# A change to a kernel

A Trainium2 kernel in Tile for eight cores. Each change is traced through the code before it is run; then its result is given, and at the end why.

## The inputs

From the reference program:

~~~python
kernel_name = 'mk_xattn_ffn_d1_seqx_r8_7290b5'
~~~

The reference program's inputs, by name, type and shape, before any split over the cores:

~~~text
x: bfloat16 [64, 64, 128]
ctx_1024: bfloat16 [64, 64, 128]
L0_xattn_ln_g: bfloat16 [128]
L0_xattn_ln_b: bfloat16 [128]
L0_xattn_cln_g: bfloat16 [128]
L0_xattn_cln_b: bfloat16 [128]
L0_xattn_Wq: bfloat16 [128, 1024]
L0_xattn_Wkv: bfloat16 [128, 128]
L0_xattn_Wo: bfloat16 [1024, 128]
L0_xattn_Wff1: bfloat16 [128, 1024]
L0_xattn_Wff2: bfloat16 [512, 128]
L0_ffn_ln1_g: bfloat16 [128]
L0_ffn_ln1_b: bfloat16 [128]
L0_ffn_ln2_g: bfloat16 [128]
L0_ffn_ln2_b: bfloat16 [128]
L0_ffn_wq: bfloat16 [128, 128]
L0_ffn_bq: bfloat16 [128]
L0_ffn_wk: bfloat16 [128, 128]
L0_ffn_bk: bfloat16 [128]
L0_ffn_wv: bfloat16 [128, 128]
L0_ffn_bv: bfloat16 [128]
L0_ffn_wo: bfloat16 [128, 128]
L0_ffn_bo: bfloat16 [128]
L0_ffn_gate_w: bfloat16 [128, 8]
L0_ffn_gate_b: bfloat16 [8]
L0_ffn_w1: bfloat16 [8, 128, 512]
L0_ffn_b1: bfloat16 [8, 512]
L0_ffn_w2: bfloat16 [8, 512, 128]
L0_ffn_b2: bfloat16 [8, 128]
~~~

## The kernel

This version passes the check below. Parts that the changes do not touch are left out, as marked.

~~~python
import numpy as np
from concourse import bass, mybir
F32 = mybir.dt.float32
BF16 = mybir.dt.bfloat16
ACTF = mybir.ActivationFunctionType
ALU = mybir.AluOpType
AX = mybir.AxisListType
EPS = 1e-5
ET = mybir.EngineType
MAN = {ET.PE, ET.Activation, ET.DVE, ET.Pool}
ENGS = (ET.PE, ET.Activation, ET.DVE, ET.Pool, ET.SP)
SH = ("core_a", "core_b", "hbm")
def _rearr(a, pat, sizes):
    def parse(t):
        groups, cur = [], None
        for tok in t.replace("(", " ( ").replace(")", " ) ").split():
            if tok == "(":
                cur = []
            elif tok == ")":
                groups.append(cur)
                cur = None
            elif cur is None:
# ... lines 23 to 41 left out
    for g in right:
# ... lines 43 to 45 left out
        out.append(n)
    return a.reshape(out)
class Buf:
    def __init__(self, make, shape, dtype, tag=None):
        self.make, self.real, self.shape, self.dtype, self.tag = make, None, shape, dtype, tag
        self.free = int(np.prod(shape[1:]))
        self.writer = np.full((4, self.free), -1, dtype=np.int32)
        self.readers = []
        self.users = set()
        if tag is None:
            self.real = make()
    def tile(self):
        if self.real is None:
            self.real = self.make()
        return self.real
    def __getitem__(self, key):
        idx = np.arange(self.free).reshape([1] + list(self.shape[1:]))
        return View(self, (), idx, 0, self.shape[0])[key]
class View:
    def __init__(self, buf, ops, idx, p0, p1):
        self.buf, self.ops, self.idx, self.p0, self.p1 = buf, ops, idx, p0, p1
    def __getitem__(self, key):
        k = key if isinstance(key, tuple) else (key,)
        f, p0, p1 = k[0], self.p0, self.p1
        if f.start is not None or f.stop is not None:
            p0, p1 = self.p0 + (f.start or 0), (self.p0 + f.stop if f.stop is not None else p1)
        return View(self.buf, self.ops + (("__getitem__", (key,), {}),), self.idx[(slice(None),) + k[1:]], p0, p1)
    def rearrange(self, pat, **kw):
        return View(self.buf, self.ops + (("rearrange", (pat,), kw),), _rearr(self.idx, pat, kw), self.p0, self.p1)
    def unsqueeze(self, d):
        return View(self.buf, self.ops + (("unsqueeze", (d,), {}),), np.expand_dims(self.idx, d), self.p0, self.p1)
    def broadcast_to(self, shape):
        return View(self.buf, self.ops + (("broadcast_to", (shape,), {}),),
                    np.broadcast_to(self.idx, [1] + list(shape[1:])), self.p0, self.p1)
    def ap(self):
        a = self.buf.tile()
        for name, args, kw in self.ops:
            a = getattr(a, name)(*args, **kw)
        return a
    def mask(self):
        m = np.zeros((4, self.buf.free), dtype=bool)
        m[self.p0 // 32:(self.p1 + 31) // 32, self.idx.reshape(-1)] = True
        return m
    def n(self):
        return int(np.prod(self.idx.shape))
def raw(x):
    return x.ap() if isinstance(x, View) else x
class Op:
    __slots__ = ("eng", "fn", "dur", "deps", "done", "mode", "bufs", "bias", "t0", "cols", "conc", "grp", "n")
class Recorder:
    LAT, SAME, phase = {"PE": 0.2, "ACT": 0.19, "DVE": 0.17, "Pool": 0.1}, {"PE": 0.0, "ACT": 0.1, "DVE": 0.12, "Pool": 0.1}, 8.6
    def __init__(self, slots):
        self.log, self.slots, self.ops, self.direct, self.bias, self.ndma, self.tdma = [], slots, [], True, 0.0, 0, 0.0
        self.issued, self.t0, self.cyc, self.grp = 0, 0.0, 0.0007, 0
    def note(self, op, reads, writes):
        i = len(self.ops)
        self.ops.append(op)
        op.t0, op.grp = self.t0, self.grp
        op.deps, op.bufs = set(), set()
        for v in reads:
            m, b = v.mask(), v.buf
            op.deps.update(int(w) for w in np.unique(b.writer[m]) if w >= 0)
            b.readers.append((i, m))
            op.bufs.add(b)
        for v in writes:
            m, b = v.mask(), v.buf
            op.deps.update(int(w) for w in np.unique(b.writer[m]) if w >= 0)
            keep = []
            for r, rm in b.readers:
                if r != i and (rm & m).any():
                    op.deps.add(r)
                    rm = rm & ~m
                    if not rm.any():
                        continue
                keep.append((r, rm))
            b.readers = keep
            b.writer[m] = i
            op.bufs.add(b)
        op.deps.discard(i)
        for b in op.bufs:
            b.users.add(i)
        return i
    def dma(self, eng, out, in_):
        nbytes = out.n() * (out.p1 - out.p0) * 2
        self.ndma += 1
        self.tdma = max(self.tdma, 1.9 + 0.36 * self.ndma) + nbytes / 345e3 + 0.02
        op = Op()
        op.eng, op.fn, op.dur, op.done, op.mode, op.bias = "DMA", None, 0.0, self.tdma, None, 0.0
        self.note(op, [], [out])
        eng.dma_start(out=out.ap(), in_=in_)
    def call(self, eng, dur, reads, fn):
        op = Op()
        op.eng, op.fn, op.dur, op.done, op.mode, op.bias = eng, fn, dur, None, None, self.bias
        self.note(op, reads, [])
    def add(self, eng, real, meth, args, kw):
        def fn():
            getattr(real, meth)(*[raw(a) for a in args], **{k: raw(v) for k, v in kw.items()})
        views = [v for v in list(args) + list(kw.values()) if isinstance(v, View)]
        out = kw["out"] if "out" in kw else args[0]
        reads = [v for v in views if v is not out]
        op = Op()
# ... lines 147 to 150 left out
        if eng == "PE":
            n = out.n()
            rhs = kw["rhs"] if "rhs" in kw else args[1]
            k, m = rhs.p1 - rhs.p0, out.p1 - out.p0
            op.conc = 1.0
            if 16 < k <= 32:
                op.conc, op.mode = 2.2, "q"
            elif m == 64 and n <= 512:
                op.conc, op.mode = 3.6, "h"
            op.cols = n * k / 128
            op.dur = max(self.cyc * 54, self.cyc * n) / op.conc
            op.n = n
        elif eng == "DVE":
            x = 1
            if bf and meth in ("tensor_scalar", "tensor_copy"):
                x = 2 if psum else 4
            elif bf and not psum and meth == "tensor_tensor":
                x = 2
            op.dur = n / 960.0 / x + 0.068 + 0.06 * (sum(isinstance(kw.get(a), View) for a in ("scalar1", "scalar2")))
            if meth == "reciprocal":
                op.dur = 0.065 + 0.00625 * n
        elif eng == "ACT":
            op.dur = n / 1200.0 + (0.052 if psum else 0.093) + 0.09 * (sum(isinstance(kw.get(a), View) for a in ("scale", "bias")))
        else:
            op.dur = 0.35 + 0.16 * n if kw.get("op") == ALU.pow else 0.12 + n * (2.1e-3 if meth == "tensor_tensor" else 0.95e-3)
        self.note(op, reads, [out])
        if self.direct:
            op.done = 0.0
            fn()
    def flush(self, t0=0.0, trials=1500, limit=1.3):
        ops, first = self.ops, self.issued
        macro, of = [], {}
        lastpe = None
        for i in range(first, len(ops)):
            o = ops[i]
            if o.done is not None:
                continue
            if o.eng == "PE" and lastpe is not None:
                m = macro[lastpe]
                tgt = [b for b in o.bufs if b.tag is not None and i in b.users and any(u == m[-1] for u in b.users)]
                seen = set().union(*(ops[j].bufs for j in range(m[-1] + 1, i))) if m[-1] + 1 < i else set()
                if tgt and not (seen & set(tgt)) and sum(ops[j].dur for j in m) + o.dur < limit and ops[m[0]].mode == o.mode:
                    m.append(i)
                    of[i] = lastpe
                    continue
            macro.append([i])
# ... lines 197 to 201 left out
        succ = [set() for _ in range(n)]
        dur = [sum(ops[j].dur for j in m) for m in macro]
        ready0 = [t0] * n
        for a, m in enumerate(macro):
            for j in m:
                ready0[a] = max(ready0[a], ops[j].t0)
                for d in ops[j].deps:
                    if d in of:
                        if of[d] != a:
                            preds[a].add(of[d])
                            succ[of[d]].add(a)
                    elif ops[d].done is not None:
                        ready0[a] = max(ready0[a], ops[d].done)
        eng = [ops[m[0]].eng for m in macro]
        path = [0.0] * n
        for a in reversed(range(n)):
            path[a] = dur[a] + max([path[x] + (self.SAME if eng[x] == eng[a] else self.LAT)[eng[a]] for x in succ[a]], default=0.0)
        psum = [[b for b in {b for j in m for b in ops[j].bufs} if b.tag is not None] for m in macro]
        uses = {}
        for a in range(n):
            for b in psum[a]:
                uses[b] = uses.get(b, 0) + 1
        pe = [[(ops[j].n, ops[j].conc, ops[j].cols) for j in m] if eng[a] == "PE" else None for a, m in enumerate(macro)]
        modes = [ops[m[0]].mode or "f" for m in macro]
        grp = [ops[m[0]].grp for m in macro]
        info = (n, eng, dur, preds, succ, ready0, psum, uses, pe, modes, t0)
        rng = np.random.default_rng(11)
        best = None
        for trial in range(trials):
# ... lines 231 to 233 left out
            if trial:
                hold = {0: rng.uniform(0, 1), 1: 0.0, 2: rng.uniform(0, 1)}
                bias = {0: 0.0, 1: rng.uniform(0, 25), 2: rng.uniform(0, 14)}
                if best is not None and trial > trials // 2:
                    bias = {g: v + rng.normal(0, 1.0) for g, v in best[2].items()}
                    noise = best[3] + rng.normal(0, 0.4, n)
                    hold = {g: v * rng.uniform(0.8, 1.2) for g, v in best[4].items()}
                elif trial % 2:
                    noise = rng.normal(0, 1.0, n)
            prio = [path[a] + bias[grp[a]] + noise[a] for a in range(n)]
            res = self.place(info, prio, [hold[grp[a]] * dur[a] for a in range(n)])
            if res is None or (best is not None and res[0] > best[0] + 1.0):
                continue
# ... lines 247 to 257 left out
        self.issued = len(ops)
        return best[0]
    CASES = ((8.6, 3250, 1.0), (7.5, 3400, 1.05), (9.7, 3100, 1.1), (6.4, 3400, 1.0))
    def replay(self, info, order, after, phase, warm, factor):
        n, eng, dur, preds, succ, ready0, psum, uses, pe, modes, t0 = info
        lat = {e: v * factor for e, v in self.LAT.items()}
        same = self.SAME
        free = {"PE": t0, "ACT": t0, "DVE": t0, "Pool": t0}
        fin, cols, streak, mode, TICK = {}, {}, {}, "f", 3.413
        for _, a, _ in sorted(order):
            e = eng[a]
            st = max(free[e], ready0[a])
            for p in preds[a]:
                st = max(st, fin[p] + (same if eng[p] == e else lat)[e])
            for p in after.get(a, ()):
                st = max(st, fin[p] + lat[e])
            d = dur[a]
            if e == "PE":
                if modes[a] != mode:
# ... lines 277 to 279 left out
                if k not in streak:
                    streak[k] = streak.get(k - 1, 0) + 1 if cols.get(k - 1, 0.0) >= warm else 0
                r = 1 / 1200.0 if streak[k] == 0 else (1 / 2400.0 if streak[k] == 1 else 1 / 1950.0)
                d = 0.0
                for nn, cc, cw in pe[a]:
                    d += max(0.026, nn * r / cc)
                    kk = int((st + d + phase) / TICK)
                    cols[kk] = cols.get(kk, 0.0) + cw
            fin[a] = free[e] = st + d
        return max(fin.values())
    def place(self, info, prio, wait):
        n, eng, dur, preds, succ, ready0, psum, uses, pe, modes, t0 = info
        lat, same = self.LAT, self.SAME
        free = {"PE": t0, "ACT": t0, "DVE": t0, "Pool": t0}
        pool = {t: [(t0, -1)] * k for t, k in self.slots.items()}
        after = {}
        held, left = set(), dict(uses)
# ... lines 297 to 304 left out
        TICK = 3.413
        while len(order) < n:
            best = None
            for e, c in avail.items():
                f = free[e]
                pick = None
# ... lines 311 to 349 left out
            for b in psum[a]:
                if b not in held:
                    held.add(b)
                    p = pool[b.tag].pop(0)[1]
                    if p >= 0:
# ... lines 355 to 360 left out
            for x in succ[a]:
# ... lines 362 to 365 left out
                if npred[x] == 0:
                    avail[eng[x]].append(x)
        return end, order, after
class Eng:
    def __init__(self, rec, name, real):
        self._rec, self._name, self._real = rec, name, real
    def __getattr__(self, meth):
        return lambda *a, **k: self._rec.add(self._name, self._real, meth, a, k)
def input_shard_spec():
    return {"x": (SH, None, None), "ctx_1024": (SH, None, None)}
def kernel(tc, ins, outs):
    nc = tc.nc
    rec = Recorder({"mm": 8})
    V, S, G, T = Eng(rec, "DVE", nc.vector), Eng(rec, "ACT", nc.scalar), Eng(rec, "Pool", nc.gpsimd), Eng(rec, "PE", nc.tensor)
    out = outs[0]
    I = lambda n: ins["L0_" + n]
# ... lines 382 to 385 left out
    ):
        class cp:
            @staticmethod
            def tile(shape, dtype, name):
                return Buf(lambda: sb.tile(shape, dtype, name=name), shape, dtype)
        class rp:
            count = 0
            @staticmethod
            def tile(shape, dtype, name, tag=None, bufs=2):
                if rec.direct:
                    return Buf(lambda: rot.tile(shape, dtype, name=name, tag=tag or name, bufs=bufs), shape, dtype)
                rp.count += 1
                return cp.tile(shape, dtype, f"{name}_{rp.count}")
        wp = cp
        def ps(name, shape=(128, 512), dtype=F32, tag="mm", bufs=2):
            tag = "mm"
            return Buf(lambda: pp.tile(list(shape), dtype, name=name, tag=tag, bufs=rec.slots[tag]), shape, dtype, tag)
        ident = cp.tile([128, 128], BF16, name="ident")
        G.memset(ident[:], 1.0)
        G.affine_select(out=ident[:], in_=ident[:], pattern=[[-1, 128]], compare_op=ALU.is_equal,
                        fill=0.0, base=0, channel_multiplier=1)
        shift = cp.tile([128, 1], F32, name="shift")
        G.memset(shift[:], -32.0)
        onesc = cp.tile([128, 1], BF16, name="onesc")
        G.memset(onesc[:], 1.0)
        mhalf = cp.tile([128, 8], F32, name="mhalf")
        G.memset(mhalf[:], -0.5)
        xs = cp.tile([128, 4, 128], BF16, name="xs")
        cs = cp.tile([128, 4, 128], BF16, name="cs")
# ... lines 415 to 418 left out
        VA = ["xattn_ln_g", "xattn_ln_b", "xattn_cln_g", "xattn_cln_b"]
        VB = ["ffn_ln1_g", "ffn_ln1_b", "ffn_ln2_g", "ffn_ln2_b", "ffn_bq", "ffn_bk", "ffn_bv"]
        vra = cp.tile([4, 128], BF16, name="vra")
# ... lines 422 to 425 left out
        wkv = cp.tile([128, 128], BF16, name="wkv")
        rec.dma(nc.sync, wkv[:], I("xattn_Wkv")[:, :])
        wq1 = cp.tile([128, 1024], BF16, name="wq1")
        rec.dma(nc.sync, wq1[:], I("xattn_Wq")[:, :])
        wf1 = cp.tile([128, 1024], BF16, name="wf1")
        rec.dma(nc.sync, wf1[:], I("xattn_Wff1")[:, :])
        wo1 = cp.tile([128, 8, 128], BF16, name="wo1")
        rec.dma(nc.sync, wo1[:], I("xattn_Wo").rearrange("(c p) n -> p c n", p=128))
        wf2r = cp.tile([128, 4, 128], BF16, name="wf2r")
        rec.dma(nc.sync, wf2r[:], I("xattn_Wff2").rearrange("(p c) n -> p c n", c=4))
        wq2 = cp.tile([128, 128], BF16, name="wq2")
        wk2 = cp.tile([128, 128], BF16, name="wk2")
        wv2 = cp.tile([128, 128], BF16, name="wv2")
        wo2 = cp.tile([128, 128], BF16, name="wo2")
# ... lines 440 to 443 left out
        vrb = cp.tile([7, 128], BF16, name="vrb")
        for i, n in enumerate(VB):
            rec.dma(nc.sync, vrb[i:i + 1, :], I(n).rearrange("(o d) -> o d", o=1))
        bo_r = cp.tile([1, 128], BF16, name="bo_r")
        rec.dma(nc.sync, bo_r[:], I("ffn_bo").rearrange("(o d) -> o d", o=1))
        b1p = cp.tile([128, 512], BF16, name="b1p")
        b2p = cp.tile([128, 128], BF16, name="b2p")
        ohp = cp.tile([128, 512], BF16, name="ohp")
# ... lines 452 to 455 left out
        gb_r = cp.tile([1, 8], BF16, name="gb_r")
        rec.dma(nc.sync, gb_r[:], I("ffn_gate_b").rearrange("(o d) -> o d", o=1))
        gw = cp.tile([128, 8], BF16, name="gw")
        rec.dma(nc.sync, gw[:], I("ffn_gate_w")[:, :])
        w1 = cp.tile([128, 8, 512], BF16, name="w1")
        w2 = cp.tile([128, 8, 4, 128], BF16, name="w2")
        rec.dma(nc.sync, w1[:], I("ffn_w1").rearrange("e d f -> d e f"))
        rec.dma(nc.sync, w2[:], I("ffn_w2").rearrange("e (p c) h -> p e c h", c=4))
        ones1 = cp.tile([1, 128], BF16, name="ones1")
        V.memset(ones1[:], 1.0)
        v1bd = cp.tile([128, 4, 2, 65], BF16, name="v1bd")
        V.memset(v1bd[:], 0.0)
        for b2 in range(2):
            V.memset(v1bd[b2 * 64:(b2 + 1) * 64, :, b2, 64:65], 1.0)
        def vec_cols(rows, names, dst):
            vps = ps("vps", (128, 8), BF16)
            n = len(names)
            T.transpose(vps[:, 0:n], rows[:], ident[0:n, 0:n])
            V.tensor_copy(out=dst[:], in_=vps[:, 0:n])
            return {nm: dst[:, i:i + 1] for i, nm in enumerate(names)}
        def ln_stats(src, hf, name):
            st = rp.tile([128, 2, 6], F32, name="st_" + name, tag="lnst" + str(hf))
            mv = rp.tile([128, 2, 2], F32, name="mv_" + name, tag="lnmv" + str(hf))
            for k in range(2):
                V.bn_stats(out=st[:, k, :], in_=src[:, hf * 2 + k, :])
            for k in range(2):
                V.bn_aggr(out=mv[:, k, :], in_=st[:, k, :])
            return mv
        def rpow(items, hf, name):
            n = len(items)
            w = rp.tile([128, 2 * n], F32, name="w_" + name, tag=f"lnw{name}{hf}")
            r = rp.tile([128, 2 * n], F32, name="r_" + name, tag=f"lnr{name}{hf}")
            for i, (mv, a, b) in enumerate(items):
                V.tensor_scalar(out=w[:, 2 * i:2 * i + 2], in0=mv[:, :, 1], scalar1=a, scalar2=b, op0=ALU.mult, op1=ALU.add)
            G.tensor_tensor(out=r[:], in0=w[:], in1=mhalf[:, 0:2 * n], op=ALU.pow)
            return [r[:, 2 * i:2 * i + 2] for i in range(n)]
        def normalize(dst, src, hf, mv, r):
            for k in range(2):
                V.tensor_scalar(out=dst[:, hf * 2 + k, :], in0=src[:, hf * 2 + k, :], scalar1=mv[:, k, 0:1], scalar2=r[:, k:k + 1],
                                op0=ALU.subtract, op1=ALU.mult)
        def transpose2(src, hf, name):
            tp = ps("tp_" + name, (128, 2, 128), BF16)
            for k in range(2):
                T.transpose(tp[:, k, :], src[:, hf * 2 + k, :], ident[:])
            return tp[:].rearrange("p k t -> p (k t)")
        def hs(hf):
            return slice(hf * 256, hf * 256 + 256)
        zx = wp.tile([128, 4, 128], BF16, name="zx")
        zc = wp.tile([128, 4, 128], BF16, name="zc")
        xnT = wp.tile([128, 512], BF16, name="xnT")
        cnT = wp.tile([128, 512], BF16, name="cnT")
        vca = cp.tile([128, 4], F32, name="vca")
        wkk = cp.tile([128, 2, 64], BF16, name="wkk")
        col = {}
        def s_ln0(hf):
            mvx = ln_stats(xs, hf, "x")
            mvc = ln_stats(cs, hf, "c")
            rx, rc = rpow([(mvx, 1.0 + EPS, EPS * EPS), (mvc, 1.0, EPS)], hf, "x")
            yield
            if hf == 0:
                col.update(vec_cols(vra, VA, vca))
            normalize(zx, xs, hf, mvx, rx)
            normalize(zc, cs, hf, mvc, rc)
            tpx = transpose2(zx, hf, "x")
            V.tensor_scalar(out=xnT[:, hs(hf)], in0=tpx, scalar1=col["xattn_ln_g"],
                            scalar2=col["xattn_ln_b"], op0=ALU.mult, op1=ALU.add)
            tpc = transpose2(zc, hf, "c")
            S.activation(out=cnT[:, hs(hf)], in_=tpc, func=ACTF.Identity,
                         scale=col["xattn_cln_g"], bias=col["xattn_cln_b"])
            if hf == 0:
                V.tensor_copy(out=wkk[:], in_=wkv[:, 0:64].unsqueeze(1).broadcast_to([128, 2, 64]))
            yield
        KT = wp.tile([128, 512], BF16, name="KT")
        QT = wp.tile([128, 8, 512], BF16, name="QT")
        def s_qkv1(hf):
            kps = ps("kps", (128, 256))
            T.matmul(kps[:], lhsT=wkk[:].rearrange("p a d -> p (a d)"), rhs=cnT[:, hs(hf)], start=True, stop=True)
            S.activation(out=KT[:, hs(hf)], in_=kps[:], func=ACTF.Copy, scale=0.125)
            vp = ps("vp1", (128, 2, 64))
            for k in range(2):
# ... lines 536 to 541 left out
            for j in range(4):
                q = ps("qps", (128, 2, 256), tag="mm" if j % 2 else "st")
                for a in range(2):
                    hp = j * 2 + a
                    T.matmul(q[:, a, :], lhsT=wq1[:, hp * 128:(hp + 1) * 128], rhs=xnT[:, hs(hf)], start=True, stop=True)
                (V.tensor_copy if j == 3 else S.copy)(out=QT[:, j * 2:j * 2 + 2, hs(hf)], in_=q[:])
                yield 0.6
        OT = wp.tile([128, 4, 8, 128], BF16, name="OT")
        PT = wp.tile([128, 4, 2, 512], BF16, name="PT")
        def s_st1(p):
            for hh in range(2):
                h0 = hh * 64
                st = ps("st", tag="st", bufs=2)
                for b2 in range(2):
                    t0 = p * 128 + b2 * 64
                    T.matmul(st[b2 * 64:b2 * 64 + 64, :], lhsT=KT[h0:h0 + 64, t0:t0 + 64],
                             rhs=QT[h0:h0 + 64, :, t0:t0 + 64], start=True, stop=True)
                S.activation(out=PT[:, p, hh, :], in_=st[:], func=ACTF.Exp)
                yield 1.0
        def s_st1_safe(p):
            for hh in range(2):
# ... lines 563 to 569 left out
                mx = rp.tile([128, 8], F32, name="mx")
                V.tensor_reduce(out=mx[:], in_=st[:], axis=AX.X, op=ALU.max)
                sm = rp.tile([128, 8, 64], F32, name="sm")
                V.tensor_tensor(out=sm[:], in0=st[:], in1=mx[:].unsqueeze(2).broadcast_to([128, 8, 64]), op=ALU.subtract)
                pe = rp.tile([128, 8, 64], BF16, name="pe")
                S.activation(out=pe[:], in_=sm[:], func=ACTF.Exp)
# ... lines 576 to 582 left out
        rc1 = [wp.tile([128, 2, 2, 2, 4], F32, name=f"rc1_{h}") for h in range(2)]
        rc2 = [wp.tile([128, 2, 16], F32, name=f"rc2_{h}") for h in range(2)]
        def s_av1(p, q):
            On = rp.tile([128, 2, 2, 2, 64], BF16, name="On", bufs=4)
            Ons[p, q] = On
            rec = rc1[p // 2][:, p % 2, q]
            for h4 in range(2):
# ... lines 590 to 595 left out
                V.tensor_tensor(out=On[:, h4].rearrange("p b h d -> p (b h) d"), in0=ovv[:, :, 0:64],
                                in1=rec[:, h4].unsqueeze(2).broadcast_to([128, 4, 64]), op=ALU.mult)
            yield 0.9
        Ons = {}
        def s_tr1(p, q):
            On = Ons[p, q]
            tp = ps("tpo", (128, 2, 2, 2, 64), BF16)
            for j in range(4):
                T.transpose(tp[:, j // 2, :, j % 2, :], On[:, j // 2, j % 2].rearrange("p h d -> p (h d)"), ident[:])
            S.copy(out=OT[:, p, 4 * q:4 * q + 4].rearrange("p h t -> p (h t)"), in_=tp[:].rearrange("p a c b i -> p (a c b i)"))
            yield 0.5
        def s_attn1(p):
            yield from s_av1(p, 0)
            yield from s_av1(p, 1)
            yield from s_tr1(p, 0)
            yield from s_tr1(p, 1)
        uT = wp.tile([128, 4, 512], BF16, name="uT")
        wf1v = wf1[:].rearrange("p (a f c) -> p a c f", a=2, c=4)
        def s_ffn(hf, j):
            gp, hps = ps("gp", (128, 2, 256))[:, :], ps("hps", (128, 2, 256))[:, :]
            for a in range(2):
                T.matmul(gp[:, a, :], lhsT=wf1v[:, 1, 2 * j + a], rhs=xnT[:, hs(hf)], start=True, stop=True)
            for a in range(2):
                T.matmul(hps[:, a, :], lhsT=wf1v[:, 0, 2 * j + a], rhs=xnT[:, hs(hf)], start=True, stop=True)
            th = rp.tile([128, 2, 256], BF16, name="th")
            S.activation(out=th[:], in_=gp, func=ACTF.Tanh, scale=0.5)
            u1 = rp.tile([128, 2, 256], BF16, name="u1")
            V.scalar_tensor_tensor(out=u1[:], in0=th[:], scalar=1.0, in1=gp, op0=ALU.add, op1=ALU.mult)
            V.tensor_tensor(out=uT[:, 2 * j:2 * j + 2, hs(hf)], in0=u1[:], in1=hps, op=ALU.mult)
            yield 1.2
        x1 = wp.tile([128, 4, 128], F32, name="x1")
        def s_out1(hf):
            h2 = slice(hf * 2, hf * 2 + 2)
            xo = ps("xo", (128, 2, 128))
            for k in range(2):
                p = hf * 2 + k
                for c in range(4):
                    T.matmul(xo[:, k, :], lhsT=uT[:, c, p * 128:(p + 1) * 128], rhs=wf2[:, c, :], start=(c == 0), stop=False)
                for hp in range(8):
                    T.matmul(xo[:, k, :], lhsT=OT[:, p, hp, :], rhs=wo1[:, hp, :], start=False, stop=(hp == 7))
            V.tensor_tensor(out=x1[:, h2], in0=xo[:], in1=xs[:, h2], op=ALU.add)
            yield 1.2
        z1 = wp.tile([128, 4, 128], BF16, name="z1")
        xp = wp.tile([128, 4, 128], F32, name="xp")
        hnT = wp.tile([128, 512], BF16, name="hnT")
        def s_ln1(hf):
            h2 = slice(hf * 2, hf * 2 + 2)
            mv1 = ln_stats(x1, hf, "x1")
            yield 1.2
            (r2,) = rpow([(mv1, 1.0 + EPS, EPS * EPS)], hf, "x1")
            (r1,) = rpow([(mv1, 1.0, EPS)], hf, "x1b")
            normalize(z1, x1, hf, mv1, r2)
            yield 1.8
            tph = transpose2(z1, hf, "h")
            V.tensor_scalar(out=hnT[:, hs(hf)], in0=tph, scalar1=col["ffn_ln1_g"],
                            scalar2=col["ffn_ln1_b"], op0=ALU.mult, op1=ALU.add)
            normalize(xp, x1, hf, mv1, r1)
            G.tensor_tensor(out=xp[:, h2], in0=xp[:, h2], in1=cbc[:].unsqueeze(1).broadcast_to([128, 2, 128]), op=ALU.add)
            yield 1.0
        Qb = wp.tile([128, 512], BF16, name="Qb")
        Kb = wp.tile([128, 512], BF16, name="Kb")
        Qx = wp.tile([128, 4, 512], BF16, name="Qx")
        Kx = wp.tile([128, 4, 512], BF16, name="Kx")
        def s_qkv2(hf, safe=False):
            k2 = ps("k2", (128, 256))
            T.matmul(k2[:], lhsT=wk2[:], rhs=hnT[:, hs(hf)], start=True, stop=True)
            S.activation(out=Kb[:, hs(hf)], in_=k2[:], func=ACTF.Identity, bias=col["ffn_bk"])
            yield 0.6
            q2 = ps("q2", (128, 256))
            T.matmul(q2[:], lhsT=wq2[:], rhs=hnT[:, hs(hf)], start=True, stop=True)
            for m in range(4):
                if m < 2:
                    V.tensor_scalar(out=Qx[:, m, hs(hf)], in0=q2[:], scalar1=msk4s[:, m:m + 1], scalar2=bqm[:, m:m + 1], op0=ALU.mult, op1=ALU.add)
                else:
                    S.activation(out=Qx[:, m, hs(hf)], in_=q2[:], func=ACTF.Identity, scale=msk4s[:, m:m + 1], bias=bqm[:, m:m + 1])
            if safe:
                V.tensor_scalar(out=Qb[:, hs(hf)], in0=q2[:], scalar1=col["ffn_bq"], scalar2=8 ** -0.5, op0=ALU.add, op1=ALU.mult)
            yield 1.2
            v2 = ps("v2", (128, 2, 128))
            for k in range(2):
                t0 = hf * 256 + k * 128
                T.matmul(v2[:, k, :], lhsT=hnT[:, t0:t0 + 128], rhs=wv2[:], start=True, stop=True)
            for b2 in range(2):
                sl = slice(b2 * 64, b2 * 64 + 64)
                S.copy(out=v2bd[sl, hf * 2:hf * 2 + 2, :, b2, 0:16], in_=v2[sl, :, :].rearrange("p k (h c) -> p k h c", c=16))
            yield 0.5
        PT2 = wp.tile([128, 4, 2, 2, 4, 64], BF16, name="PT2")
        On2 = wp.tile([128, 4, 128], BF16, name="On2")
        OT2 = wp.tile([128, 4, 2, 64], BF16, name="OT2")
        def s_max2(hf):
            V.tensor_tensor(out=Kx[:, :, hs(hf)], in0=Kb[:, hs(hf)].unsqueeze(1).broadcast_to([128, 4, 256]), in1=mskx[:], op=ALU.mult)
            mmh = mm2[hf][:].rearrange("p (g a m) -> p g a m", g=4, m=4)
            for g in range(4):
# ... lines 689 to 699 left out
            D2 = rp.tile([128, 2, 4, 64], BF16, name="D2")
            V.tensor_tensor(out=D2[:], in0=mt[:].rearrange("p (b i) -> p b i", b=2).unsqueeze(2).broadcast_to([128, 2, 4, 64]),
                            in1=nd2[:].unsqueeze(1).broadcast_to([128, 2, 4, 64]), op=ALU.mult)
            D2s[hf] = D2
            yield 1.0
        D2s = {}
        def s_exp2(hf, safe=False):
# ... lines 707 to 723 left out
        x2 = wp.tile([128, 4, 128], F32, name="x2")
        res = wp.tile([128, 4, 128], F32, name="res")
        def s_av2(hf):
            h2 = slice(hf * 2, hf * 2 + 2)
            rec2 = rc2[hf]
            for pl in range(2):
# ... lines 730 to 736 left out
                for hh in range(2):
                    sl = slice(hh * 64, hh * 64 + 64)
                    V.tensor_tensor(out=On2[sl, p].rearrange("p (g d) -> p g d", d=8), in0=ov2[sl, :, hh * 8:hh * 8 + 8],
                                    in1=rec2[sl, pl].unsqueeze(2).broadcast_to([64, 16, 8]), op=ALU.mult)
            yield 1.6
            tp2 = ps("tp2", (128, 2, 128), BF16)
# ... lines 743 to 747 left out
            for k in range(2):
                for b2 in range(2):
                    for hh in range(2):
                        T.matmul(ao[b2 * 64:b2 * 64 + 64, k, :], lhsT=OT2[:, hf * 2 + k, hh, :], rhs=wo2z[:, b2, hh, :],
                                 start=(hh == 0), stop=(hh == 1))
            V.tensor_tensor(out=x2[:, h2], in0=ao[:], in1=xp[:, h2], op=ALU.add)
            G.tensor_tensor(out=res[:, h2], in0=x1[:, h2], in1=x2[:, h2], op=ALU.add)
            yield 0.8
        z2 = wp.tile([128, 4, 128], BF16, name="z2")
        h2T = wp.tile([128, 512], BF16, name="h2T")
        oh = wp.tile([128, 4, 8], F32, name="oh")
        ohb = wp.tile([128, 4, 8], BF16, name="ohb")
        hm = wp.tile([128, 8, 512], BF16, name="hm")
        mid = wp.tile([128, 4, 512], BF16, name="mid")
        ob = [wp.tile([128, 128], BF16, name=f"ob{k}") for k in range(4)]
        w1v = w1[:].rearrange("p e (f c) -> p e c f", c=4)
        def s_gate(hf):
            h2 = slice(hf * 2, hf * 2 + 2)
            mv2 = ln_stats(x2, hf, "x2")
            yield 1.0
            (r3,) = rpow([(mv2, 1.0, EPS)], hf, "x2")
            normalize(z2, x2, hf, mv2, r3)
            yield 1.5
            tpz = transpose2(z2, hf, "z2")
            V.tensor_scalar(out=h2T[:, hs(hf)], in0=tpz, scalar1=col["ffn_ln2_g"],
                            scalar2=col["ffn_ln2_b"], op0=ALU.mult, op1=ALU.add)
            yield 1.0
            lps = ps("lps", (128, 2, 8))
            for k in range(2):
                t0 = hf * 256 + k * 128
                T.matmul(lps[:, k, :], lhsT=h2T[:, t0:t0 + 128], rhs=gw[:], start=True, stop=False)
                T.matmul(lps[:, k, :], lhsT=ones1[:], rhs=gb_r[:], start=False, stop=True)
            lmx = rp.tile([128, 2], F32, name="lmx")
            V.tensor_reduce(out=lmx[:], in_=lps[:], axis=AX.X, op=ALU.max)
            eq = rp.tile([128, 2, 8], F32, name="eq")
            V.tensor_tensor(out=eq[:], in0=lps[:], in1=lmx[:].unsqueeze(2).broadcast_to([128, 2, 8]), op=ALU.is_equal)
            V.tensor_tensor(out=eq[:], in0=eq[:], in1=iotaE[:].unsqueeze(1).broadcast_to([128, 2, 8]), op=ALU.mult)
            emx = rp.tile([128, 2], F32, name="emx")
            V.tensor_reduce(out=emx[:], in_=eq[:], axis=AX.X, op=ALU.max)
            V.tensor_tensor(out=ohb[:, h2], in0=eq[:], in1=emx[:].unsqueeze(2).broadcast_to([128, 2, 8]), op=ALU.is_equal)
            V.tensor_copy(out=oh[:, h2], in_=ohb[:, h2])
            yield 2.0
            otp = ps("otp", (8, 2, 128), BF16)
            for k in range(2):
                T.transpose(otp[:, k, :], ohb[:, hf * 2 + k, :], ident[:])
            V.tensor_copy(out=ohp[0:8, hs(hf)], in_=otp[:].rearrange("p k t -> p (k t)"))
            yield 0.5
        def s_mask(hf):
            for j in range(4):
                mk = ps("mk", (128, 2, 256), tag="st", bufs=2)
                for a in range(2):
                    T.matmul(mk[:, a, :], lhsT=selE[:, 2 * j + a, :], rhs=ohp[:, hs(hf)], start=True, stop=True)
                hb = h2T[:, hs(hf)].unsqueeze(1).broadcast_to([128, 2, 256])
                if j % 2 == 0:
                    V.tensor_tensor(out=hm[:, 2 * j:2 * j + 2, hs(hf)], in0=hb, in1=mk[:], op=ALU.mult)
                else:
                    mkb = rp.tile([128, 2, 256], BF16, name="mkb")
                    S.copy(out=mkb[:], in_=mk[:])
                    V.tensor_tensor(out=hm[:, 2 * j:2 * j + 2, hs(hf)], in0=hb, in1=mkb[:], op=ALU.mult)
                yield 0.7
        def mp_mm(mp, hf, j):
            for a in range(2):
                c = 2 * j + a
                T.matmul(mp[:, a, :], lhsT=b1p[:].rearrange("p (f c) -> p c f", c=4)[:, c], rhs=ohp[:, hs(hf)], start=True, stop=False)
                for e in range(8):
                    T.matmul(mp[:, a, :], lhsT=w1v[:, e, c], rhs=hm[:, e, hs(hf)], start=False, stop=(e == 7))
        def s_moe1(hf):
            rec.cyc = 0.00045
            for j in range(2):
                mp = ps("mp", (128, 2, 256))[:, :]
                mp_mm(mp, hf, j)
                if j % 2 == 0:
                    S.activation(out=mid[:, 2 * j:2 * j + 2, hs(hf)], in_=mp, func=ACTF.Relu)
                else:
                    V.tensor_scalar(out=mid[:, 2 * j:2 * j + 2, hs(hf)], in0=mp, scalar1=0.0, scalar2=None, op0=ALU.max)
                yield 2.5
        dg = [cp.tile([128, 8, 128], BF16, name=f"dg{k}") for k in range(4)]
        def s_diag(k):
            G.tensor_tensor(out=dg[k][:], in0=ident[:].unsqueeze(1).broadcast_to([128, 8, 128]),
                            in1=oh[:, k, :].unsqueeze(2).broadcast_to([128, 8, 128]), op=ALU.mult)
            yield 0.1
        def yp_mm(yp, k, e0, n, c, m=128):
            T.matmul(yp, lhsT=mid[:, c, k * 128:(k + 1) * 128], rhs=w2[:, e0:e0 + n, c, :], start=(c == 0), stop=(c == 3))
        def yo_mm(yo, k, ym, e0, n):
            if e0 == 0:
                T.matmul(yo[:], lhsT=ohp[:, k * 128:(k + 1) * 128], rhs=b2p[:], start=True, stop=False)
            for e in range(e0, e0 + n):
                T.matmul(yo[:], lhsT=dg[k][:, e, :], rhs=ym[:, e, :], start=False, stop=(e == 7))
        def s_moe2(k):
            ym = rp.tile([128, 8, 128], BF16, name="ym")
# ... lines 838 to 847 left out
            yo_mm(yo, k, ym, 0, 8)
            V.tensor_tensor(out=ob[k][:], in0=yo[:], in1=res[:, k, :], op=ALU.add)
            yield 0.6
        def last_moe(send):
            mps = [ps("mp", (128, 2, 256))[:, :] for _ in range(2)]
            for j in range(2):
                mp_mm(mps[j], 1, j)
                if j == 0:
                    S.activation(out=mid[:, 0:2, hs(1)], in_=mps[0], func=ACTF.Relu)
                else:
                    V.tensor_scalar(out=mid[:, 2:4, hs(1)], in0=mps[1], scalar1=0.0, scalar2=None, op0=ALU.max)
            ym = [rp.tile([128, 8, 128], BF16, name="ym") for _ in range(2)]
            ya, yb, yc = [ps("yp", (128, 4, 128))[:, :] for _ in range(3)]
# ... lines 861 to 869 left out
            yo_mm(yo, 2, ym[0], 0, 8)
            V.tensor_tensor(out=ob[2][:], in0=yo[:], in1=res[:, 2, :], op=ALU.add)
            send(2)
            S.copy(out=ym[1][:, 0:4, :], in_=yc)
# ... lines 874 to 880 left out
            yo_mm(yo, 3, ym[1], 0, 8)
            V.tensor_tensor(out=ob[3][:], in0=yo[:], in1=res[:, 3, :], op=ALU.add)
            send(3)
        bvb = cbc = mm2 = msk4 = mskx = msk4s = bqm = nd2 = pmx = red4 = red8 = sel2 = v2bd = vcb = wf2 = wo2z = iotaE = selE = None
        every = [sb.tile([128, 8, 128], BF16, name=f"every{k}") for k in range(4)]
        ov = out.rearrange("(r k b) s d -> k (b s) r d", r=8, b=2)
        with tc.collective(replica_groups=[list(range(8))], shared_outs=[t[:] for t in every], sems=4) as cc:
            def send(k):
                cc.remote_dma_broadcast_einops(every[k][:], ob[k][:].ap(), remote_sem=cc.sems[k], repeat="R p f -> S p R f")
            def store(k):
                cc.wait_inc(cc.sems[k], 16, acquire=[every[k][:]])
                nc.sync.dma_start(out=ov[k], in_=every[k][:])
            def consts1():
                nonlocal bvb, cbc, msk4, msk4s, bqm, pmx, v2bd, vcb, wf2, wo2z
                rec.t0 = 6.8
                wf2 = cp.tile([128, 4, 128], BF16, name="wf2")
                G.tensor_scalar(out=wf2[:], in0=wf2r[:], scalar1=0.5, scalar2=0.0, op0=ALU.mult, op1=ALU.add)
                vcb = cp.tile([128, 7], F32, name="vcb")
                col.update(vec_cols(vrb, VB, vcb))
                v2bd = cp.tile([128, 4, 8, 2, 17], BF16, name="v2bd")
                G.memset(v2bd[:], 0.0)
                for b2 in range(2):
                    G.memset(v2bd[b2 * 64:(b2 + 1) * 64, :, :, b2, 16:17], 1.0)
                msk4 = cp.tile([128, 4], F32, name="msk4")
                V.tensor_reduce(out=msk4[:], in_=ident[:].rearrange("p (g m d) -> p m g d", g=4, m=4), axis=AX.XY, op=ALU.add)
                msk4s = cp.tile([128, 4], F32, name="msk4s")
                V.tensor_scalar(out=msk4s[:], in0=msk4[:], scalar1=8 ** -0.5, scalar2=None, op0=ALU.mult)
                bqm = cp.tile([128, 4], F32, name="bqm")
                V.tensor_scalar(out=bqm[:], in0=msk4s[:], scalar1=col["ffn_bq"], scalar2=None, op0=ALU.mult)
                pmx = cp.tile([128, 2, 2, 128], BF16, name="pmx")
                G.memset(pmx[:], 0.0)
                idv = ident[:].rearrange("p (a h d) -> p h a d", h=2, d=8)
                for b2 in range(2):
                    for hh in range(2):
                        G.tensor_copy(out=pmx[:, b2, hh].rearrange("p (a b d) -> p a b d", b=2, d=8)[:, :, b2, :], in_=idv[:, hh])
                wo2z = cp.tile([128, 2, 2, 128], BF16, name="wo2z")
                wps = ps("wps", (128, 2, 2, 128))
                for b2 in range(2):
                    for hh in range(2):
                        T.matmul(wps[:, b2, hh, :], lhsT=pmx[:, b2, hh, :], rhs=wo2[:], start=True, stop=True)
                S.copy(out=wo2z[:], in_=wps[:])
                bvb = cp.tile([128, 128], BF16, name="bvb")
                V.tensor_copy(out=bvb[:], in_=col["ffn_bv"].broadcast_to([128, 128]))
                cps = ps("cps", (128, 128))
                T.matmul(cps[:], lhsT=bvb[:], rhs=wo2[:], start=True, stop=False)
                T.matmul(cps[:], lhsT=ones1[:], rhs=bo_r[:], start=False, stop=True)
                cbc = cp.tile([128, 128], F32, name="cbc")
# ... lines 928 to 930 left out
            def consts2():
                nonlocal iotaE, selE
                rec.t0 = 6.8
                selE = cp.tile([128, 8, 128], BF16, name="selE")
                G.memset(selE[:], 1.0)
                G.affine_select(out=selE[:], in_=selE[:], pattern=[[-1, 8], [0, 128]], compare_op=ALU.is_equal,
                                fill=0.0, base=0, channel_multiplier=1)
                iotaE = cp.tile([128, 8], F32, name="iotaE")
                for e in range(8):
                    G.memset(iotaE[:, e:e + 1], float(8 - e))
                rec.t0 = 0.0
                yield 0.2
            def consts_safe():
                nonlocal mskx, mm2, nd2, red4, red8, sel2
                mskx = cp.tile([128, 4, 256], BF16, name="mskx")
                G.tensor_scalar(out=mskx[:], in0=msk4[:].unsqueeze(2).broadcast_to([128, 4, 256]), scalar1=1.0, scalar2=0.0, op0=ALU.mult, op1=ALU.add)
                sel2 = cp.tile([128, 2, 64], BF16, name="sel2")
                nd2 = cp.tile([128, 4, 64], BF16, name="nd2")
                red8 = cp.tile([128, 8], F32, name="red8")
                V.tensor_reduce(out=red8[:], in_=ident[:].rearrange("p (g q m) -> p q g m", g=4, m=4), axis=AX.XY, op=ALU.add)
                V.tensor_copy(out=sel2[:], in_=red8[:, 0:2].unsqueeze(2).broadcast_to([128, 2, 64]))
                red4 = cp.tile([128, 4], F32, name="red4")
                V.tensor_reduce(out=red4[:], in_=ident[:].rearrange("p (q m) -> p m q", m=4), axis=AX.X, op=ALU.add)
                V.tensor_scalar(out=nd2[:], in0=red4[:].unsqueeze(2).broadcast_to([128, 4, 64]), scalar1=-1.0, scalar2=None, op0=ALU.mult)
                mm2 = [cp.tile([128, 128], BF16, name="mm2")]
                for t in mm2:
                    G.memset(t[:], 0.0)
            flag4 = wp.tile([128, 4], F32, name="flag4")
            def check(hf):
                rs = (rc1[hf][:].rearrange("p a b c d -> p (a b c d)"), rc2[hf][:].rearrange("p a b -> p (a b)"))
                for n, r in enumerate(rs):
                    lo = rp.tile([128, 32], F32, name="lo")
                    V.tensor_scalar(out=lo[:], in0=r, scalar1=1e25, scalar2=None, op0=ALU.is_le)
                    f = flag4[:, 2 * hf + n:2 * hf + n + 1]
                    V.scalar_tensor_tensor(out=lo[:], in0=r, scalar=1e-30, in1=lo[:], op0=ALU.is_ge, op1=ALU.mult)
                    V.tensor_reduce(out=f, in_=lo[:], axis=AX.X, op=ALU.min)
            def flag_value():
                fb = wp.tile([128, 1], BF16, name="fb")
                V.tensor_reduce(out=fb[:], in_=flag4[:], axis=AX.X, op=ALU.min)
                fp = ps("fp", (1, 1))
                T.matmul(fp[:], lhsT=fb[:], rhs=onesc[:], start=True, stop=True)
                fi = wp.tile([1, 1], mybir.dt.int32, name="fi")
                V.tensor_copy(out=fi[:], in_=fp[:])
                return fi
            def chain(hf):
                a, b = 2 * hf, 2 * hf + 1
                for _ in s_ln0(hf):
                    pass
                for g in (s_ffn(hf, 0), s_qkv1(hf), s_ffn(hf, 1), s_st1(a), s_st1(b), s_av1(a, 0), s_av1(a, 1), s_tr1(a, 0), s_av1(b, 0),
                          s_tr1(a, 1), consts1() if hf == 0 else (), s_av1(b, 1), s_tr1(b, 0), s_tr1(b, 1),
                          s_out1(hf), s_ln1(hf), s_qkv2(hf), consts2() if hf == 0 else (), s_exp2(hf), s_av2(hf), s_gate(hf), s_mask(hf), s_diag(a), s_diag(b)):
                    yield from g
                check(hf)
            def moe(hf):
                for g in (s_moe1(hf), s_moe2(2 * hf), s_moe2(2 * hf + 1)):
                    yield from g
            def run(*gens):
                for g in gens:
                    for _ in g:
                        pass
# ... lines 991 to 1003 left out
            with tc.If(bad, preferred_fallthrough_block=False) as branch:
                def rotate(t, split, **kw):
                    v = t[:].rearrange("p " + split, **kw)
                    a, b, n = v.idx.shape[1], v.idx.shape[3], v.idx.shape[2]
                    tmp = rp.tile([128, a, n, b], t.dtype, name="rot" + str(t.dtype), tag=f"rot{t.dtype}{a * n * b}", bufs=1)
                    V.tensor_copy(out=tmp[:, :], in_=v)
                    V.tensor_copy(out=v[:, :, 0:n - 1], in_=tmp[:, :, 1:n])
                    V.tensor_copy(out=v[:, :, n - 1:n], in_=tmp[:, :, 0:1])
# ... lines 1012 to 1041 left out
~~~

## The check

Each version is built for the chip and then run in the instruction-level simulator with its race detector on. The run must end, and the outputs must be finite and agree with the reference within bounds. A version can fail by a data race, a semaphore race, a deadlock, NaN or inf, wrong values, a read of memory that it has not written, or a refusal by the build. The simulator fills memory that was never written with NaN and refuses most reads of bytes that still belong to an earlier tile. Tile gives a tile its slot at its first write; tiles of one tag take their slots in the order in which the code first writes them, while other ready work may be reordered; a deadlock over slots is found when the kernel is built. The race detector takes semaphore waits and drains, with what follows from them, as order. Queue order serves between TensorE's matmuls and transposes, except in the row-tile case below; on another engine it does not order a compute instruction's write after an earlier compute instruction's read, whatever the distance. It also counts as data races, when nothing orders them, two engines on one PSUM bank and 32-partition quadrant, reads included; two matmuls from different row tiles of one tiling mode into one bank and quadrant; and two Pool instructions in which different Q7 cores both read or both write the same 16 partitions, the cores being counted from each operand's start partition. A wait on an engine's compute instruction covers its earlier compute instructions. Most reads of SBUF or PSUM bytes last written under another tensor's name are refused, padding included.

## Change 1, to the kernel above

~~~diff
--- before.py
+++ after.py
@@ -172,7 +172,7 @@
         elif eng == "ACT":
             op.dur = n / 1200.0 + (0.052 if psum else 0.093) + 0.09 * (sum(isinstance(kw.get(a), View) for a in ("scale", "bias")))
         else:
-            op.dur = 0.35 + 0.16 * n if kw.get("op") == ALU.pow else 0.12 + n * (2.1e-3 if meth == "tensor_tensor" else 0.95e-3)
+            op.dur = 0.35 + 0.16 * n if ALU.pow in (kw.get("op"), kw.get("op1")) else 0.12 + n * (2.1e-3 if meth == "tensor_tensor" else 0.95e-3)
         self.note(op, reads, [out])
         if self.direct:
             op.done = 0.0
@@ -483,6 +483,10 @@
             return mv
         def rpow(items, hf, name):
             n = len(items)
+            if n == 1:
+                r = rp.tile([128, 2], F32, name="r_" + name, tag=f"lnr{name}{hf}")
+                G.tensor_scalar(out=r[:], in0=items[0][0][:, :, 1], scalar1=items[0][2] / items[0][1], scalar2=-0.5, op0=ALU.add, op1=ALU.pow)
+                return [r[:, 0:2]]
             w = rp.tile([128, 2 * n], F32, name="w_" + name, tag=f"lnw{name}{hf}")
             r = rp.tile([128, 2 * n], F32, name="r_" + name, tag=f"lnr{name}{hf}")
             for i, (mv, a, b) in enumerate(items):
@@ -638,6 +642,7 @@
         z1 = wp.tile([128, 4, 128], BF16, name="z1")
         xp = wp.tile([128, 4, 128], F32, name="xp")
         hnT = wp.tile([128, 512], BF16, name="hnT")
+        g1s = cp.tile([128, 1], F32, name="g1s")
         def s_ln1(hf):
             h2 = slice(hf * 2, hf * 2 + 2)
             mv1 = ln_stats(x1, hf, "x1")
@@ -647,7 +652,7 @@
             normalize(z1, x1, hf, mv1, r2)
             yield 1.8
             tph = transpose2(z1, hf, "h")
-            V.tensor_scalar(out=hnT[:, hs(hf)], in0=tph, scalar1=col["ffn_ln1_g"],
+            V.tensor_scalar(out=hnT[:, hs(hf)], in0=tph, scalar1=g1s[:, 0:1],
                             scalar2=col["ffn_ln1_b"], op0=ALU.mult, op1=ALU.add)
             normalize(xp, x1, hf, mv1, r1)
             G.tensor_tensor(out=xp[:, h2], in0=xp[:, h2], in1=cbc[:].unsqueeze(1).broadcast_to([128, 2, 128]), op=ALU.add)
@@ -780,8 +785,8 @@
             lmx = rp.tile([128, 2], F32, name="lmx")
             V.tensor_reduce(out=lmx[:], in_=lps[:], axis=AX.X, op=ALU.max)
             eq = rp.tile([128, 2, 8], F32, name="eq")
-            V.tensor_tensor(out=eq[:], in0=lps[:], in1=lmx[:].unsqueeze(2).broadcast_to([128, 2, 8]), op=ALU.is_equal)
-            V.tensor_tensor(out=eq[:], in0=eq[:], in1=iotaE[:].unsqueeze(1).broadcast_to([128, 2, 8]), op=ALU.mult)
+            for k in range(2):
+                V.scalar_tensor_tensor(out=eq[:, k, :], in0=lps[:, k, :], scalar=lmx[:, k:k + 1], in1=iotaE[:], op0=ALU.is_equal, op1=ALU.mult)
             emx = rp.tile([128, 2], F32, name="emx")
             V.tensor_reduce(out=emx[:], in_=eq[:], axis=AX.X, op=ALU.max)
             V.tensor_tensor(out=ohb[:, h2], in0=eq[:], in1=emx[:].unsqueeze(2).broadcast_to([128, 2, 8]), op=ALU.is_equal)
@@ -901,6 +906,7 @@
                 G.memset(v2bd[:], 0.0)
                 for b2 in range(2):
                     G.memset(v2bd[b2 * 64:(b2 + 1) * 64, :, :, b2, 16:17], 1.0)
+                V.tensor_scalar(out=g1s[:], in0=col["ffn_ln1_g"], scalar1=(1.0 + EPS) ** -0.5, scalar2=None, op0=ALU.mult)
                 msk4 = cp.tile([128, 4], F32, name="msk4")
                 V.tensor_reduce(out=msk4[:], in_=ident[:].rearrange("p (g m d) -> p m g d", g=4, m=4), axis=AX.XY, op=ALU.add)
                 msk4s = cp.tile([128, 4], F32, name="msk4s")
~~~

### Trace

1. The hunks, in the diff's order.
 - `Recorder.add`: the Pool cost formula takes its pow branch when either `op` or `op1` is `ALU.pow`. Only `op.dur` is touched.
 - `rpow`: a new branch for `n == 1`. It allocates only `r` ([128, 2] F32, tag `lnr{name}{hf}`) and issues one Pool `tensor_scalar` (add, then pow) on `mv[:, :, 1]`. The `w` tile, the DVE `tensor_scalar` and the read of `mhalf` go for these calls.
 - `g1s`: a new [128, 1] F32 SBUF buffer.
 - `s_ln1`: `scalar1` of the `hnT` write becomes `g1s[:, 0:1]`.
 - `s_gate`: two DVE `tensor_tensor` on `eq` become two `scalar_tensor_tensor`, one per `k`.
 - `consts1`: one DVE `tensor_scalar` writes `g1s`.

2. Cost line: `ALU.pow in (kw.get("op"), kw.get("op1"))`. For the old call `op=ALU.pow` it is true, as before. For the new call `op1=ALU.pow` it is true, giving 0.35 + 0.16*2 = 0.67. For the `G.tensor_scalar` of `wf2`, `op1` is `ALU.add`, so false. For `memset` both are None, so false. Does this line change dependencies? No: `self.note(op, reads, [out])` follows independently. Only the priorities of the search and hence the chosen order can shift. `place` and part of `flush` are left out; the printed part of `place` counts a PSUM buffer as held at its first use and pops a slot from `pool[b.tag]`, and `preds` come from `deps`. The changed ops add no PSUM buffer. No printed line lets a new duration break the order.

3. Which calls take the new branch? `s_ln0` passes two items, so n = 2 and the old path stays, with `mhalf[:, 0:4]` written by `G.memset(mhalf[:], -0.5)`. `s_ln1` makes two calls with one item each, and `s_gate` one. Items are `(mv, a, b)`, so `items[0][0]` is the `mv` buffer, `items[0][1]` is a and `items[0][2]` is b.

4. Arithmetic of `rpow`. Old: (a*var + b)^-0.5. New: (var + b/a)^-0.5, which is a^0.5 times the old one.
 - `s_ln1`, r1: a = 1.0, b = EPS, so identical.
 - `s_gate`, r3: a = 1.0, b = EPS, so identical.
 - `s_ln1`, r2: a = 1.00001, b = 1e-10; b/a is about 9.9999e-11 and the result is larger by 1.00001^0.5.
 Does anything restore that factor? `g1s = ffn_ln1_g * (1.0 + EPS) ** -0.5`, and `hnT = tph * g1s + ffn_ln1_b`. The factor multiplies only the z term and not the bias, which is where it belongs. `z1` is read, in printed lines, only by `transpose2(z1, hf, "h")`. The product equals the old one up to rounding of about 5e-6, far below the bf16 step of `z1`.

5. Does a nonpositive base reach the pow? `var` comes from `bn_aggr` on `x1` or, in `s_gate`, on `x2`, and b/a is positive, as in the old expression. The base is at the same scale as before; no new NaN source.

6. Legality of the Pool instruction. The operands are `mv` (SBUF F32) and `r` (SBUF F32); neither is in PSUM, which the Trainium skill bars for GPSIMD. The input view is `mv[:, :, 1]`: the index array [1, 2, 2] becomes [1, 2], and the AP is [128, 2] with a step of 2 elements, 8 bytes. The output is [128, 2]. Shapes agree. Immediate scalars in a Pool `tensor_scalar` with two ops already occur: `G.tensor_scalar(out=wf2[:], ..., scalar1=0.5, scalar2=0.0, op0=ALU.mult, op1=ALU.add)`. Pow on Pool already occurs in `tensor_tensor`. Whether pow as `op1` of a Pool `tensor_scalar` is accepted, the Trainium skill does not say. It remains the least supported point, with nothing printed against it.

7. Ordering around the Pool instruction. `bn_aggr` on DVE writes `mv`; the old DVE op between it and Pool is gone, and with it the wait of Pool on `w`. The new wait is Pool on `mv`: `reads` includes the `in0` view, so the recorder adds the dependency, and Tile sees the same access when `fn()` issues the instruction. `normalize` reads `r` as `scalar2` on DVE, an RAW Tile covers by semaphore. In `s_ln1` two such Pool ops come in a row: both read `mv` from partition 0 and write different `r` buffers, so core k stays on its own 16 partitions in both. The Q7 rule counts different cores on the same partitions, which does not arise.

8. Slots of `r`. When `rec.direct` is false, `rp.tile` makes a fresh `cp.tile` named, for the first call in `s_ln1`, `r_x1_<count>`, unique by `rp.count`. In direct mode the tag is `lnrx1{hf}`, `lnrx1b{hf}` or, in `s_gate`, `lnrx2{hf}` with `bufs=2`, the same shape and tag as before for n = 1. Dropping `w` only frees space: 8 bytes of data per call. `g1s` adds one small padded tile, more than offset by the dropped `w` tiles in the recorded path.

9. Is `g1s` written before it is read? It is created in the kernel body before any generator runs. `consts1` writes it whole, [128, 1], after `col.update(vec_cols(vrb, VB, vcb))`, so `col["ffn_ln1_g"]` exists. `consts1` does not assign `g1s`, so the closure needs no `nonlocal`. In `chain(0)`, `consts1()` stands ahead of `s_ln1(hf)`. For `chain(1)` the interleaving in `run`'s neighbourhood is partly left out; but `s_ln1` still looks up `col["ffn_ln1_b"]` and uses `cbc[:]`, and `cbc` is None until a point later in `consts1` than the `g1s` write. No yield is printed between `col.update` and the write. So any recording that reached `s_ln1` before had already recorded the place where `g1s` is now written. The mask of `g1s[:, 0:1]` covers its one column, so the recorder adds the RAW dependency and no reordering can lift the read over it.

10. Operand rules of the `hnT` op: `tph` in PSUM is the sole tensor input; `scalar1` (g1s, F32) and `scalar2` (a column of `vcb`, F32) share a dtype, which the Trainium skill requires of two pointer scalars. For the `g1s` write, in0 is an F32 SBUF column and the scalar an immediate.

11. `s_gate`, k = 0: `in0=lps[:, 0, :]` [128, 8] PSUM, `scalar=lmx[:, 0:1]` [128, 1], `in1=iotaE[:]` [128, 8] SBUF, output `eq[:, 0, :]`. k = 1 is alike with index 1. The value is (lps == lmx) * iotaE, the product of the two removed ops. Only one tensor input is in PSUM. `lmx` is the F32 max of F32 logits, so equality still finds the maximum. Both halves of `eq` are written before `V.tensor_reduce(out=emx[:], in_=eq[:]...)`. `iotaE` comes from `consts2`, ahead of `s_gate` in `chain(0)`, and was read in the same place before. The `scalar` view is found by `views` over `kw.values()`, so `lmx` enters `reads`.

12. PSUM access in step 11: `lps` was read by DVE twice and now three times, after the same TensorE writes. The same engine reads, so no new two-engine pairing on the bank arises, and the slot is released after the last reader.

13. Weighing. The algebra is closed, the `g1s` fold applies to the only biased layer norm with a not 1, and all new reads have a recorded writer. The riskiest new access is the read of `g1s` in `s_ln1`, closed by the `consts1` write sitting ahead of `cbc`, which `s_ln1` also needs. The remaining doubt is acceptance of pow as `op1` on Pool and the shifted schedule through unseen parts of `place`. The forecast is a pass.

Verdict before the run: it passes the check (chance of passing: 88 in 100).

### Result

The version was refused by the build.

~~~text
AssertionError: tensor_scalar on nc.gpsimd: op0=add and op1=pow must each be one of bypass, add, subtract, mult, max, min, is_equal, is_gt, is_ge, is_le, is_lt, the Pool engine's TENSOR_SCALAR op set (neuron-cc: NCC_IXCG966 "Instruction engine check failed (Pool)"; a bit-vector op pair is a Vector-engine-only form there, NCC_IBIR766). not_equal and the bit-vector ops run on nc.vector.tensor_scalar; divide, pow, mod and abs_max on neither engine's tensor_scalar
~~~

## Trying a fix

The message refuses the Pool `tensor_scalar` with `op0=add` and `op1=pow`: both ops must be in the listed set, and add is while pow is not. The only call with that pair is the one the change put under `if n == 1:` in `rpow`. Step 6 left its acceptance open. The message bars pow from the Vector engine's `tensor_scalar` too, so moving the call would not help. The old path raised to -0.5 with a Pool `tensor_tensor` against `mhalf`, which the passing kernel builds. A repair that keeps this branch can supply a legal add of b/a and that form of pow. Both can run on Pool, which keeps the DVE step and the `w` tile out: the add writes `r`, then the pow works in place. No other printed `tensor_scalar` uses pow.

~~~diff
--- before.py
+++ after.py
@@ -486,5 +486,6 @@
             if n == 1:
                 r = rp.tile([128, 2], F32, name="r_" + name, tag=f"lnr{name}{hf}")
-                G.tensor_scalar(out=r[:], in0=items[0][0][:, :, 1], scalar1=items[0][2] / items[0][1], scalar2=-0.5, op0=ALU.add, op1=ALU.pow)
+                G.tensor_scalar(out=r[:], in0=items[0][0][:, :, 1], scalar1=items[0][2] / items[0][1], scalar2=0.0, op0=ALU.add, op1=ALU.add)
+                G.tensor_tensor(out=r[:], in0=r[:], in1=mhalf[:, 0:2], op=ALU.pow)
                 return [r[:, 0:2]]
             w = rp.tile([128, 2 * n], F32, name="w_" + name, tag=f"lnw{name}{hf}")
~~~

Both Pool ops are now in accepted forms, and r equals (var + b/a) to the power -0.5, so the fold into `g1s` still holds. The in-place read of `r` is recorded, stays on each core's own partitions and is ordered by Tile. The tile count is unchanged against the failing version. What remains is a second refusal hidden behind this one, such as in the `scalar_tensor_tensor` of `s_gate`, or a shifted schedule; both look unlikely. Chance of passing: 88 in 100.

The patched version passed the check.

The run confirms that the `op0=add`, `op1=pow` pair was what the build refused and that no second refusal lay behind it; the version was not run on a chip. The patch cures the fault. It gives up the single Pool instruction for two dependent ones, but keeps the DVE step and the `w` tile out of the `n == 1` path. The `g1s` fold and the `s_gate` hunk passed with it, not tested alone.

## Why change 1 failed

The rule comes from the message: an ALU op is allowed per instruction form and engine, and pow lies outside `tensor_scalar` on Pool and on the Vector engine alike. Before the change `rpow` kept to it: its `V.tensor_scalar` did only mult and add, and the power ran as a Pool `tensor_tensor` with `mhalf` as the exponent. One-item calls, two in `s_ln1` and one in `s_gate`, left that path.

On a chip. The build refuses this version, so no program exists and nothing reaches a chip.

The trace in hindsight. Step 6 went wrong. It supported the instruction with "Pow on Pool already occurs in `tensor_tensor`" and with a Pool `tensor_scalar` of mult and add, which are two different facts. It took an op's legality in one instruction as support for the same op in another on the same engine, and closed on "nothing printed against it", an absence of evidence.

The printed code gave a hint: the old `rpow` did its mult and add in a `tensor_scalar`, yet kept a whole tile, `mhalf`, filled with -0.5 so that pow could run as `tensor_tensor`. A constant exponent would ordinarily be an immediate, so that detour suggested a restriction, though it did not state the rule.

Step 13 named the right doubt but ranked the `g1s` read as the riskiest access and left 88 for a pass. It was also wrong to call the folded one "the only biased layer norm with a not 1": the first item of `s_ln0` has a = 1.0 + EPS and a bias, `xattn_ln_b`, but as one of two items it keeps the old path, so the slip did no harm. Step 4 put the difference at about 5e-6 throughout, but `z1` is rounded to bf16 after the factor is in it, so an element near a rounding boundary can move by a whole bf16 step; the outputs still agreed within the bounds. Of the deciding steps, 9 and the algebra of 4 hold: the patched version keeps that algebra and the `g1s` fold and passes.

To carry over. When a change moves an ALU op into another instruction form, check that op against the set allowed for that instruction on that engine: pow in a Pool `tensor_tensor` does not make pow legal in `tensor_scalar`. A constant tile used where an immediate would do is a hint of such a limit.
